# Attention softmax guard: a tighter score bound and two added waits ahead of the GpSimd and VectorE batch loops

A Trainium2 kernel in raw Bass, reviewed for correctness before it was run.

## The reference

~~~python
import numpy as np
import jax
import jax.numpy as jnp
def _softmax(x, axis=-1):
    return jax.nn.softmax(x, axis=axis)
def _gelu(x):
    return jax.nn.gelu(x, approximate=True)
def _silu(x):
    return jax.nn.silu(x)
def _sigmoid(x):
    return jax.nn.sigmoid(x)
def _layernorm(x, axis=-1, eps=1e-05):
    m = jnp.mean(x, axis=axis, keepdims=True)
    v = jnp.var(x, axis=axis, keepdims=True)
    return (x - m) / jnp.sqrt(v + eps)
def _scatter_add(tgt, idx, src, axis=0):
    return tgt.at[idx].add(src)
def _segment_sum(src, seg, n):
    return jax.ops.segment_sum(src, seg, n)
kernel_name = 'mk_seq_postln_d1_jaxref_r4_233e1b'
def setup_inputs(seed: int=0):
    np.random.seed(seed)
    _w = jnp.asarray
    def _L0_attn_setup():
        import jax, jax.numpy as jnp
        import numpy as np
        D_MODEL = 512
        HEADS = 16
        HEAD_DIM = D_MODEL // HEADS
        key = jax.random.key(seed)
        k1, k2, k3 = jax.random.split(key, 3)
        B, S = (1, 512)
        x = jax.random.normal(k1, (B, S, D_MODEL), dtype=jnp.float32)
        Wqkv_w = jax.random.normal(k2, (D_MODEL + 2 * HEAD_DIM, D_MODEL), dtype=jnp.float32) * D_MODEL ** (-0.5)
        Wqkv_b = jnp.zeros((D_MODEL + 2 * HEAD_DIM,), dtype=jnp.float32)
        out_w = jax.random.normal(k3, (D_MODEL, D_MODEL), dtype=jnp.float32) * D_MODEL ** (-0.5)
        out_b = jnp.zeros((D_MODEL,), dtype=jnp.float32)
        return {'x': x, 'Wqkv_w': Wqkv_w, 'Wqkv_b': Wqkv_b, 'out_w': out_w, 'out_b': out_b}
    _L0_attn_in = _L0_attn_setup()
    def _L0_ffn_setup():
        import jax, jax.numpy as jnp
        import numpy as np
        B, S, D, E, FF, TOPK = (4, 512, 512, 8, 128, 2)
        key = jax.random.key(seed)
        k0, k1, k2, k3, k4 = jax.random.split(key, 5)
        x = jax.random.normal(k0, (B, S, D), dtype=jnp.float32)
        router_w = jax.random.normal(k1, (E, D), dtype=jnp.float32) * 0.02
        w1 = jax.random.normal(k2, (E, D, FF), dtype=jnp.float32) * 0.02
        w2 = jax.random.normal(k3, (E, FF, D), dtype=jnp.float32) * 0.02
        w3 = jax.random.normal(k4, (E, D, FF), dtype=jnp.float32) * 0.02
        return {'x': x, 'router_w': router_w, 'w1': w1, 'w2': w2, 'w3': w3}
    _L0_ffn_in = _L0_ffn_setup()
    _d = {'L0_attn_x': _L0_attn_in['x'], 'L0_attn_Wqkv_w': _L0_attn_in['Wqkv_w'], 'L0_attn_Wqkv_b': _L0_attn_in['Wqkv_b'], 'L0_attn_out_w': _L0_attn_in['out_w'], 'L0_attn_out_b': _L0_attn_in['out_b'], 'L0_ffn_router_w': _L0_ffn_in['router_w'], 'L0_ffn_w1': _L0_ffn_in['w1'], 'L0_ffn_w2': _L0_ffn_in['w2'], 'L0_ffn_w3': _L0_ffn_in['w3']}
    _x0 = _d['L0_attn_x']
    _d['L0_attn_x'] = jax.random.normal(jax.random.fold_in(jax.random.key(seed), 1), (2, 2048, 512), dtype=_x0.dtype)
    del _x0
    return _d
def reference(L0_attn_x, L0_attn_Wqkv_w, L0_attn_Wqkv_b, L0_attn_out_w, L0_attn_out_b, L0_ffn_router_w, L0_ffn_w1, L0_ffn_w2, L0_ffn_w3):
    def _L0_attn_ref(x, Wqkv_w, Wqkv_b, out_w, out_b):
        import jax, jax.numpy as jnp
        import numpy as np
        D_MODEL = 512
        HEADS = 16
        HEAD_DIM = D_MODEL // HEADS
        B, S, _ = x.shape
        qkv = jnp.einsum('bsd,ed->bse', x, Wqkv_w) + Wqkv_b
        q = qkv[..., :D_MODEL]
        k = qkv[..., D_MODEL:D_MODEL + HEAD_DIM]
        v = qkv[..., D_MODEL + HEAD_DIM:]
        q = q.reshape(B, S, HEADS, HEAD_DIM)
        scale = 1.0 / np.sqrt(HEAD_DIM)
        scores = jnp.einsum('bqhd,bkd->bhqk', q, k) * scale
        min_val = jnp.finfo(scores.dtype).min
        causal = jnp.tril(jnp.ones((S, S), dtype=bool))
        scores = jnp.where(causal[None, None], scores, min_val)
        attn = jax.nn.softmax(scores, axis=-1)
        ctx = jnp.einsum('bhqk,bkd->bqhd', attn, v)
        ctx = ctx.reshape(B, S, D_MODEL)
        out = jnp.einsum('bsd,ed->bse', ctx, out_w) + out_b
        return out
    def _L0_ffn_ref(x, router_w, w1, w2, w3):
        import jax, jax.numpy as jnp
        import numpy as np
        B, S, D, E, FF, TOPK = (4, 512, 512, 8, 128, 2)
        bsz, seq, dim = x.shape
        num_experts = router_w.shape[0]
        x_flat = x.reshape(-1, dim)
        expert_scores = x_flat @ router_w.T
        top_scores, selected = jax.lax.top_k(expert_scores, TOPK)
        top_scores = jax.nn.softmax(top_scores.astype(jnp.float32), axis=-1).astype(x.dtype)
        flat_expert_idx = selected.reshape(-1)
        num_tokens_per_expert = jnp.bincount(flat_expert_idx, length=num_experts)
        sorted_indices = jnp.argsort(flat_expert_idx, stable=True)
        scatter_indices = sorted_indices // TOPK
        x_gathered = x_flat[scatter_indices]
        scores_sorted = top_scores.reshape(-1)[sorted_indices]
        xb = x_gathered.astype(jnp.bfloat16)
        gs = num_tokens_per_expert.astype(jnp.int32)
        w1b = w1.astype(jnp.bfloat16)
        w2b = w2.astype(jnp.bfloat16)
        w3b = w3.astype(jnp.bfloat16)
        x1 = jax.lax.ragged_dot(xb, w1b, gs)
        x3 = jax.lax.ragged_dot(xb, w3b, gs)
        h = jax.nn.silu(x1) * x3
        routed = jax.lax.ragged_dot(h, w2b, gs).astype(x.dtype)
        weighted = routed * scores_sorted[:, None]
        out_flat = jnp.zeros_like(x_flat).at[scatter_indices].add(weighted)
        return out_flat.reshape(bsz, seq, dim)
    x = L0_attn_x
    x = _layernorm(x + _L0_attn_ref(x, L0_attn_Wqkv_w, L0_attn_Wqkv_b, L0_attn_out_w, L0_attn_out_b), axis=-1)
    x = _layernorm(x + _L0_ffn_ref(x, L0_ffn_router_w, L0_ffn_w1, L0_ffn_w2, L0_ffn_w3), axis=-1)
    return x
_drawn_inputs = setup_inputs
def setup_inputs(seed=0):
    import zlib
    import numpy as np
    out = dict(_drawn_inputs(seed))
    spreads = {'L0_attn_Wqkv_b': (0.0, 0.1), 'L0_attn_out_b': (0.0, 0.1)}
    factors = {'L0_ffn_router_w': 3.723, 'L0_ffn_w1': 3.29, 'L0_ffn_w2': 3.215, 'L0_ffn_w3': 3.214}
    for name, (base, spread) in spreads.items():
        noise = np.random.default_rng([zlib.crc32(name.encode()), seed]).standard_normal(out[name].shape)
        drawn = base * np.exp(spread * noise) if base else spread * noise
        out[name] = jnp.asarray(drawn.astype(out[name].dtype))
    for name, factor in factors.items():
        out[name] = (out[name] * factor).astype(out[name].dtype)
    return out
~~~

## The kernel before

This version passed the check below.

Parts that the change does not touch are left out, as marked.

~~~python
from contextlib import ExitStack, nullcontext
import concourse.bass as bass
from concourse import mybir
F32, F32R, BF16, U32 = mybir.dt.float32, mybir.dt.float32r, mybir.dt.bfloat16, mybir.dt.uint32
ACT, ALU, AX = mybir.ActivationFunctionType, mybir.AluOpType, mybir.AxisListType.X
P = 128
B, S, D = 2, 2048, 512
H, HD = 16, 32
E, FF = 8, 128
EPS = 1e-5
SCALE = HD ** -0.5
BT = 512
NG = S // BT
DC = D // P
TB = BT // P
NQ = S // P
HC = P // HD
HJ = H // HC
W = H * P
HW = W // 2
PAIR = 2 * P
NP = 5
LAG = 2
CLAG = 2
DLAG = 4
DLAG0 = 3
BOUND = 60.0
BOUND_KV = 1e9
EARLY, LATE = range(5), range(5, E)
VCOLS = 1344
TILES = [(q, k) for q in range(NQ) for k in [q] + list(range(q))]
FIRST = [TILES.index((q, q)) for q in range(NQ)]
LAST = [FIRST[q] + q for q in range(NQ)]
NT = len(TILES)
ADDS = NT - NQ
PV_ORDER = [t for q in range(NQ) for t in
            ([FIRST[q] + 1, FIRST[q]] + list(range(FIRST[q] + 2, LAST[q] + 1)) if q % TB
             else range(FIRST[q], LAST[q] + 1))]
def denominators_at(t):
    return [q for q in range(NQ) if LAST[q] + (DLAG0 if q < TB else DLAG) == t]
def adds_until(t):
    return t - TILES[t][0] if t != FIRST[TILES[t][0]] else t - TILES[t][0] + 1
CHUNKS = [[(c, min(BT, (q + 1) * P - c)) for c in range(0, (q + 1) * P, BT)] for q in range(NQ)]
BLOCK_MAXIMA = [sum(H * len(CHUNKS[q]) for q in range(TB * g, TB * (g + 1))) for g in range(NG)]
def build(nc, xT, x, wqkvT, bq, bvk, owT, ob, rT, w1, w2, w3, out):
    ctx = ExitStack()
    with ctx:
        def sb(name, shape, dt=F32):
            return ctx.enter_context(nc.sbuf_tensor(name, shape, dt))
        def sem(name):
            return ctx.enter_context(nc.semaphore(name))
        wq_hi = sb("wq_hi", [P, DC, D + 2 * HD], F32R)
        wq_lo = sb("wq_lo", [P, DC, D + 2 * HD], F32R)
        ow_hi = sb("ow_hi", [P, DC, D], F32R)
        ow_lo = sb("ow_lo", [P, DC, D], F32R)
        rT_sb = sb("rT_sb", [P, DC, HD])
        fold_sel = sb("fold_sel", [P, E])
        w1_sb = sb("w1_sb", [P, E, DC, FF], BF16)
        w3_sb = sb("w3_sb", [P, E, DC, FF], BF16)
        w2_sb = sb("w2_sb", [P, E, D], BF16)
        bq_sb = sb("bq_sb", [P, DC])
        bvk_sb = sb("bvk_sb", [2 * HD, 1])
        ob_sb = sb("ob_sb", [P, D])
        ident = sb("ident", [P, P])
        ones = sb("ones", [P, HD])
        iota8 = sb("iota8", [P, E])
        mhalf = sb("mhalf", [P, TB])
        pick = sb("pick", [P, E], F32R)
        q_hi = sb("q_hi", [P, HJ, BT], F32R)
        q_lo = sb("q_lo", [P, HJ, BT], F32R)
        k_st = sb("k_st", [P, S], F32R)
        v_sb = sb("v_sb", [P, NQ, HD])
        q_st = [sb(f"q_st{i}", [P, H, PAIR], F32R) for i in range(2)]
        prob = [sb(f"prob{i}", [P, W]) for i in range(NP)]
        psum_k = [sb(f"psum_k{i}", [P, W]) for i in range(2)]
        rden = sb("rden", [P, BT])
        ctxn = sb("ctxn", [P, HJ, BT])
        head_pick = sb("head_pick", [P, HC], BF16)
        ones_b = sb("ones_b", [HD, 1], BF16)
        norms = sb("norms", [P, 2])
        top_norms = sb("top_norms", [P, 2])
        kv_top = sb("kv_top", [P, 1])
        verdict = sb("verdict", [P, 3])
        no_shift = sb("no_shift", [P, 1], mybir.dt.int32)
        causal_min = sb("causal_min", [P, P])
        chunk_max = sb("chunk_max", [P, NG])
        row_max = sb("row_max", [P, TB, H])
        minus_max = sb("minus_max", [P, TB, H])
        res = [sb(f"res{i}", [P, TB, D]) for i in range(2)]
        stats = sb("stats", [P, TB, 6])
        mv = sb("mv", [P, TB, 2])
        rstd = sb("rstd", [P, TB])
        rsc = sb("rsc", [P, TB, E])
        top8 = sb("top8", [P, TB, E])
        tidx = sb("tidx", [P, TB, E], U32)
        tix = sb("tix", [P, TB, 2])
        dtop = sb("dtop", [P, TB])
        etop = sb("etop", [P, TB])
        den2 = sb("den2", [P, TB])
        wtop = sb("wtop", [P, TB, 2])
        g01 = sb("g01", [P, TB, 2, E])
        gate = sb("gate", [P, TB, E])
        ghl = sb("ghl", [P, TB, 2 * E])
        gT = sb("gT", [P, BT], F32R)
        pick_f = prob[1][:, 0:E]
        x1T = prob[0][:, :].rearrange("p (c t) -> p c t", c=DC)
        hT = psum_k[0][:, :].bitcast(BF16).rearrange("p (e t) -> p e t", e=E)
        silu = [prob[1][:, i * BT:(i + 1) * BT] for i in range(4)]
        prod = [prob[2][:, i * BT:(i + 1) * BT] for i in range(4)]
        rpart = rden
        x1Tb = prob[3][:, 0:DC * BT // 2].bitcast(BF16).rearrange("p (c t) -> p c t", c=DC)
        squares = psum_k[1][:, 0:HJ * BT // 2].bitcast(BF16).rearrange("p (j t) -> p j t", j=HJ)
        squares_kv = psum_k[1][0:HD, HJ * BT // 2:(HJ + 2) * BT // 2].bitcast(BF16).rearrange("p (n t) -> p n t", n=2)
        vT_sb = psum_k[1][0:HD, (HJ + 2) * BT // 2:(HJ + 4) * BT // 2]
        xT_raw = [res[i][:, :, :].rearrange("p t d -> p (t d)").rearrange("p (c t) -> p c t", c=DC) for i in range(2)]
        stack_rows = q_st[0][:, :, :].rearrange("p h n -> p (h n)").rearrange("p (n c t) -> p n c t", n=2, c=DC)
        xT_hi, xT_lo = stack_rows[:, 0], stack_rows[:, 1]
        wq_raw = [prob[2 + c // 2][:, (c % 2) * (D + 2 * HD):(c % 2 + 1) * (D + 2 * HD)] for c in range(DC)]
        ow_raw = psum_k[0][:, :].rearrange("p (c e) -> p c e", c=DC)
        ctx_hi, ctx_lo = q_hi, q_lo
        sc = ctx.enter_context(nc.psum_tensor("sc", [P, 3, 2, 512], F32))
        LOW = [sc[:, i // 2, i % 2, :] for i in range(6)]
        top = [ctx.enter_context(nc.psum_tensor(f"bank{i}", [P, 512], F32)) for i in (6, 7)]
# ... lines 124 to 127 left out
        ow_high = sem("ow_high")
        ow_low = sem("ow_low")
        weights_in = sem("weights_in")
        experts_in = sem("experts_in")
        const_step = sem("const_step")
        consts_ready = sem("consts_ready")
        pick_ready = sem("pick_ready")
        rT_cleared = sem("rT_cleared")
        xT_in = sem("xT_in")
# ... lines 137 to 196 left out
        GAIN = {
# ... lines 198 to 233 left out
                sp.dma_start(xT_raw[0][:, c, :], xT[0, c * P:(c + 1) * P, 0:BT]).then_inc(first_in[c], 16)
            def load_x(seq, g):
                sp.dma_start(res[g % 2][:, :, :], x[seq, (g % NG) * BT:(g % NG + 1) * BT, :]
                             .rearrange("(t p) d -> p t d", p=P)).then_inc(res_in[g % 2], 16)
            def stack_queries(b, g):
                sp.wait_ge(low_out, count(b, low_out, 5 * (g + 1)))
                for half in range(2):
                    for c in range(HC):
                        for part in range(4):
                            src = (q_hi, q_hi, q_lo, q_lo)[part]
                            sp.dma_start(
                                q_st[half][part * HD:(part + 1) * HD, c * HJ:(c + 1) * HJ, :].bitcast(F32),
                                src[c * HD:(c + 1) * HD, :, half * PAIR:(half + 1) * PAIR].bitcast(F32),
                            ).then_inc(stack_in[half][c], 16)
            sp.wait_ge(first_low, 2 * DC)
            load_x(0, 0)
            stack_queries(0, 0)
            with sp.Fori(0, B) as b:
                def sequence_of(g):
                    return b if g < NG else nc.s_assert_within(
                        b + 1, 1, B - 1, skip_runtime_bounds_check_because="if_more is around it")
                def load_xT(g):
                    sp.dma_start(xT_raw[g % 2], xT[sequence_of(g), :, (g % NG) * BT:(g % NG + 1) * BT]
                                 .rearrange("(c p) t -> p c t", p=P)).then_inc(xT_in, 16)
                def store(g):
                    for t in range(TB):
                        sp.wait_ge(out_ready, count(b, out_ready, TB * g + t + 1))
                        sp.sem_inc(waited_apart, 1)
                        row = g * BT + t * P
                        sp.dma_start(out[b, row:row + P, :], res[g % 2][:, t, :]).then_inc(stored[g % 2], 16)
                for g in range(NG):
                    if g:
                        store(g - 1)
                    with if_more(sp, b, g):
                        if g:
                            sp.wait_ge(stored[(g + 1) % 2], count(b, stored[(g + 1) % 2], 16 * TB * ((g + 1) // 2)))
                            sp.sem_inc(waited_apart, 1)
                        load_xT(g + 1)
                        sp.wait_ge(xT_low, count(b, xT_low, g + 1))
                        sp.sem_inc(waited_apart, 1)
                        load_x(sequence_of(g + 1), g + 1)
                        stack_queries(b, g + 1)
                store(NG - 1)
                sp.wait_ge(stored[(NG - 1) % 2], count(b, stored[(NG - 1) % 2], GAIN[stored[(NG - 1) % 2]]))
                sp.sem_inc(waited_apart, 1)
            sp.wait_ge(stored[0], B * GAIN[stored[0]])
            sp.wait_ge(stored[1], B * GAIN[stored[1]])
        @block.gpsimd
        def _(pool):
            steps = [0]
            def step(ins):
                steps[0] += 1
                ins.then_inc(const_step, 1)
                pool.wait_ge(const_step, steps[0])
            nc.gpsimd.memset(rT_sb[:, :, :], 0.0).then_inc(rT_cleared, 1)
            step(nc.gpsimd.memset(ident[:, :], 0.0))
            step(nc.gpsimd.affine_select(out=ident[:, :], in_=ident[:, :], compare_op=ALU.not_equal, fill=1.0,
                                         base=0, pattern=[[-1, P]], channel_multiplier=1))
            step(nc.gpsimd.memset(pick_f, 0.0))
            for off in (0, E):
                step(nc.gpsimd.affine_select(out=pick_f, in_=pick_f, compare_op=ALU.not_equal,
                                             fill=1.0, base=-off, pattern=[[-1, E]],
                                             channel_multiplier=1))
            for e in range(E):
                step(nc.gpsimd.memset(iota8[:, e:e + 1], float(e)))
            step(nc.gpsimd.memset(ones[:, :], 1.0))
            step(nc.gpsimd.memset(ones_b[:, :], 1.0))
            step(nc.gpsimd.memset(kv_top[:, :], 0.0))
            step(nc.gpsimd.memset(head_pick[:, :], 1.0))
            step(nc.gpsimd.affine_select(out=head_pick[:, :], in_=head_pick[:, :], compare_op=ALU.is_ge, fill=0.0,
                                         base=0, pattern=[[-HD, HC]], channel_multiplier=1))
            step(nc.gpsimd.affine_select(out=head_pick[:, :], in_=head_pick[:, :], compare_op=ALU.is_ge, fill=0.0,
                                         base=HD - 1, pattern=[[HD, HC]], channel_multiplier=-1))
            step(nc.gpsimd.memset(causal_min[:, :], 3e38))
            step(nc.gpsimd.affine_select(out=causal_min[:, :], in_=causal_min[:, :], compare_op=ALU.is_ge,
                                         fill=-3e38, base=0, pattern=[[-1, P]], channel_multiplier=1))
            step(nc.gpsimd.memset(mhalf[:, :], -0.5))
            step(nc.gpsimd.memset(ghl[:, :, :], 0.0))
            step(nc.gpsimd.memset(fold_sel[:, :], 0.0))
            for c in range(HC):
                step(nc.gpsimd.affine_select(out=fold_sel[:, :], in_=fold_sel[:, :], compare_op=ALU.not_equal,
                                             fill=1.0, base=-c * HD, pattern=[[-1, E]], channel_multiplier=1))
            nc.gpsimd.memset(rden[:, :], 0.0).then_inc(consts_ready, 1)
            pool.wait_ge(first_in[DC - 1], 2 * 16)
            for dst, src in ((w1_sb, w1), (w3_sb, w3)):
                for c in range(DC):
                    pool.dma_start(dst[:, :, c, :], src[:, c * P:(c + 1) * P, :].rearrange("e p f -> p e f")).then_inc(experts_in, 16)
            pool.dma_start(w2_sb[:, :, :], w2.rearrange("e f d -> f e d")).then_inc(experts_in, 16)
            def top_of_norms(b, g):
                pool.wait_ge(norms_ready, count(b, norms_ready, g + 1))
                pool.sem_inc(waited_apart, 1)
                nc.gpsimd.partition_all_reduce(top_norms[:, :], norms[:, :], P,
                                               bass.bass_isa.ReduceOp.max).then_inc(top_ready, 1)
            top_of_norms(0, 0)
            pool.wait_ge(weights_in, 3 * 16)
            with pool.Fori(0, B) as b:
                def mask(q):
                    t = FIRST[q]
                    for half in range(2):
                        pool.wait_ge(exped, count(b, exped, 2 * t + half + 1))
                        pool.sem_inc(waited_apart, 1)
                        tile = prob[t % NP][:, half * HW:(half + 1) * HW].rearrange("p (h q) -> p h q", h=H // 2)
                        nc.gpsimd.affine_select(out=tile, in_=tile, compare_op=ALU.is_ge, fill=0.0, base=0,
                                                pattern=[[0, H // 2], [1, P]], channel_multiplier=-1).then_inc(masked, 1)
                def add(t):
                    q, _ = TILES[t]
                    acc, cols = psum_k[q % 2], slice(VCOLS, W)
                    pool.wait_ge(exped, count(b, exped, 2 * (t + 1)))
                    first = prob[(t - 1) % NP] if t - 1 == FIRST[q] else acc
                    if t - 1 == FIRST[q]:
                        pool.wait_ge(masked, count(b, masked, 2 * (q + 1)))
                        if q >= 3:
                            pool.wait_ge(summed, count(b, summed, q - 1))
                    else:
                        pool.wait_ge(add_g, count(b, add_g, adds_until(t) - 1))
                    nc.gpsimd.tensor_tensor(out=acc[:, cols], in0=first[:, cols],
                                            in1=prob[t % NP][:, cols], op=ALU.add).then_inc(add_g, 1)
                def add_bias(g, t):
                    pool.wait_ge(res_in[g % 2], count(b, res_in[g % 2], 16 * (g // 2 + 1)))
                    nc.gpsimd.tensor_tensor(out=res[g % 2][:, t, :], in0=res[g % 2][:, t, :],
                                            in1=ob_sb[:, :], op=ALU.add).then_inc(biased, 1)
                def make_rstd(n):
                    pool.wait_ge(mv_ready, count(b, mv_ready, n))
                    pool.sem_inc(waited_apart, 1)
                    nc.gpsimd.tensor_scalar(rstd[:, :], mv[:, :, 1], EPS, None, ALU.add).then_inc(eps_in, 1)
                    pool.wait_ge(eps_in, count(b, eps_in, n))
                    nc.gpsimd.tensor_tensor(out=rstd[:, :], in0=rstd[:, :], in1=mhalf[:, :],
                                            op=ALU.pow).then_inc(rstd_ready, 1)
                for g in range(NG):
                    for q in range(TB * g, TB * (g + 1)):
                        mask(q)
                        if q == TB * g and g:
                            make_rstd(2 * g)
                        if q % TB and q > 1:
                            add(LAST[q - 1])
                        for t in range(FIRST[q] + 1, LAST[q] + (q % TB == TB - 1)):
                            add(t)
                        for t in ([0], [1], [2, 3], [])[q % TB]:
                            add_bias(g, t)
                    with if_more(pool, b, g):
                        pool.wait_ge(xT_high, count(b, xT_high, g + 1))
                        nc.gpsimd.tensor_tensor(out=xT_lo, in0=xT_raw[(g + 1) % 2],
                                                in1=xT_hi.bitcast(F32), op=ALU.subtract).then_inc(xT_low, 1)
                    make_rstd(2 * g + 1)
                    with if_more(pool, b, g):
                        top_of_norms(b, g + 1)
                make_rstd(2 * NG)
        @block.scalar
        def _(act):
            for c in range(DC):
                act.dma_start(wq_raw[c], wqkvT[c * P:(c + 1) * P, :]).then_inc(first_in[c], 16)
            act.dma_start(bq_sb[:, :], bq).then_inc(biases_in, 16)
            act.dma_start(bvk_sb[:, :], bvk).then_inc(biases_in, 16)
            act.wait_ge(rT_cleared, 1)
            nc.scalar.activation(etop[:, :], rT_sb[:, 0, E:E + TB], ACT.Copy)
            for c in range(DC):
                act.wait_ge(first_in[c], 2 * 16)
                nc.scalar.activation(wq_hi[:, c, :], wq_raw[c], ACT.Copy).then_inc(first_high, 1)
                nc.scalar.activation(xT_hi[:, c, :], xT_raw[0][:, c, :], ACT.Copy).then_inc(first_high, 1)
            act.dma_start(rT_sb[:, :, 0:E], rT.rearrange("(c p) e -> p c e", p=P)).then_inc(weights_in, 16)
            act.dma_start(ob_sb[:, :], ob.rearrange("(a n) -> a n", a=1).broadcast_to([P, D])).then_inc(weights_in, 16)
            act.dma_start(ow_raw, owT.rearrange("(c p) e -> p c e", p=P)).then_inc(weights_in, 16)
            act.wait_ge(biases_in, 2 * 16)
            def split_high_k(b, g):
                act.wait_ge(projected, count(b, projected, 5 * g + 1))
                cols = slice((g % NG) * BT, (g % NG + 1) * BT)
                nc.scalar.activation(vT_sb[:, :], LOW[4][0:HD, :], ACT.Identity, bias=bvk_sb[0:HD, :])
                for part in (0, 2):
                    last = nc.scalar.activation(k_st[part * HD:(part + 1) * HD, cols], LOW[4][HD:2 * HD, :],
                                                ACT.Identity, bias=bvk_sb[HD:2 * HD, :])
                last.then_inc(high_out, 1)
            def square_kv(b, g):
                cols = slice((g % NG) * BT, (g % NG + 1) * BT)
                if g:
                    act.wait_ge(normed, count(b, normed, g))
                act.wait_ge(high_out, count(b, high_out, 5 * g + 1))
                nc.scalar.activation(squares_kv[:, 0, :], vT_sb[:, :], ACT.Square)
                nc.scalar.activation(squares_kv[:, 1, :], k_st[0:HD, cols].bitcast(F32), ACT.Square)
            def split_high_q(b, g, j):
                act.wait_ge(projected, count(b, projected, 5 * g + 2 + j))
                nc.scalar.activation(q_hi[:, j, :], q_bank(g, j), ACT.Identity,
                                     bias=bq_sb[:, j:j + 1]).then_inc(high_out, 1)
            def square_q(b, g, j):
                act.wait_ge(high_out, count(b, high_out, 5 * g + 2 + j))
                ins = nc.scalar.activation(squares[:, j, :], q_hi[:, j, :].bitcast(F32), ACT.Square)
                if j == HJ - 1:
                    ins.then_inc(squared, 1)
            split_high_k(0, 0)
            for j in range(HJ):
                split_high_q(0, 0, j)
            square_kv(0, 0)
# ... lines 425 to 429 left out
            act.wait_ge(const_step, 6)
            nc.scalar.activation(pick[:, :], pick_f, ACT.Copy).then_inc(pick_ready, 1)
            nc.scalar.activation(gT[:, :], rden[:, :], ACT.Copy).then_inc(pick_ready, 1)
            act.wait_ge(pick_ready, 2)
            with act.Fori(0, B) as b:
                def exp_tile(t):
# ... lines 436 to 468 left out
                    act.wait_ge(dtop_ready, count(b, dtop_ready, g + 1))
                    nc.scalar.activation(etop[:, :], dtop[:, :], ACT.Exp).then_inc(etop_ready, 1)
                    for e in range(E):
                        act.wait_ge(up_done, count(b, up_done, E * g + e + 1))
                        if e >= 4:
                            act.wait_ge(prod_done, count(b, prod_done, E * g + e - 3))
                        nc.scalar.activation(silu[e % 4], LOW[2 * (e % 3)], ACT.Silu).then_inc(silu_done, 1)
                        if e == 2:
                            act.wait_ge(gates_turned, count(b, gates_turned, g + 1))
                            nc.scalar.activation(gT[0:2 * E, :], top[0][0:2 * E, :], ACT.Copy).then_inc(gT_ready, 1)
                for g in range(NG):
                    t1 = LAST[TB * g + TB - 1]
                    for t in range(FIRST[TB * g], t1 + 1):
                        exp_tile(t)
                        if t == t1 - 1:
                            split_high_context(g, 0)
                    split_high_context(g, 1)
                    with if_more(act, b, g):
                        split_high_x(g + 1)
                    split_high_context(g, 2)
                    split_high_context(g, TB - 1)
                    with if_more(act, b, g):
                        split_high_k(b, g + 1)
                        square_kv(b, g + 1)
                        for j in range(3):
                            split_high_q(b, g + 1, j)
                            square_q(b, g + 1, j)
                    keep_x1Tb(g)
                    with if_more(act, b, g):
                        split_high_q(b, g + 1, 3)
                        square_q(b, g + 1, 3)
                    finish(g)
        @block.vector
        def _(dve):
            for c in range(DC):
                dve.wait_ge(first_high, 2 * c + 1)
                nc.vector.tensor_tensor(wq_lo[:, c, :], wq_raw[c], wq_hi[:, c, :].bitcast(F32),
                                        ALU.subtract).then_inc(first_low, 1)
                dve.wait_ge(first_high, 2 * c + 2)
                nc.vector.tensor_tensor(xT_lo[:, c, :], xT_raw[0][:, c, :], xT_hi[:, c, :].bitcast(F32),
                                        ALU.subtract).then_inc(first_low, 1)
            dve.wait_ge(consts_ready, 1)
            dve.wait_ge(biases_in, 2 * 16)
            def split_low_k(b, g):
                cols = slice((g % NG) * BT, (g % NG + 1) * BT)
                dve.wait_ge(high_out, count(b, high_out, 5 * g + 1))
                for part in (1, 3):
                    last = nc.vector.scalar_tensor_tensor(
                        out=k_st[part * HD:(part + 1) * HD, cols], in0=LOW[4][HD:2 * HD, :],
                        scalar=bvk_sb[HD:2 * HD, :], in1=k_st[0:HD, cols].bitcast(F32),
                        op0=ALU.add, op1=ALU.subtract)
                last.then_inc(low_out, 1)
            def split_low_q(b, g, j):
                dve.wait_ge(high_out, count(b, high_out, 5 * g + 2 + j))
                nc.vector.scalar_tensor_tensor(
                    out=q_lo[:, j, :], in0=q_bank(g, j), scalar=bq_sb[:, j:j + 1],
                    in1=q_hi[:, j, :].bitcast(F32), op0=ALU.add, op1=ALU.subtract).then_inc(low_out, 1)
            def keep_v(b, g):
                dve.wait_ge(vT_turned, count(b, vT_turned, g + 1))
                nc.vector.tensor_copy(v_sb[:, TB * (g % NG):TB * (g % NG + 1), :],
                                      LOW[5][:, 0:TB * HD].rearrange("p (t d) -> p t d", t=TB)).then_inc(v_ready, 1)
            def fold_norms(b, g):
                dve.wait_ge(normed, count(b, normed, g + 1))
                if g:
                    dve.wait_ge(top_ready, count(b, top_ready, g))
                    dve.sem_inc(waited_apart, 1)
                src = LOW[5]
                nc.vector.reduce_max(norms[:, 0:1], src[:, 0:TB * H], AX)
                nc.vector.reduce_max(norms[:, 1:2], src[:, TB * H:TB * (H + 1)], AX).then_inc(norms_ready, 1)
            def judge(b, g):
                done = [4 * g]
                def guard_link(ins):
                    done[0] += 1
                    ins.then_inc(guard_step, 1)
                    dve.wait_ge(guard_step, count(b, guard_step, done[0]))
                    dve.sem_inc(waited_apart, 1)
                dve.wait_ge(top_ready, count(b, top_ready, g + 1))
                if g % NG:
                    guard_link(nc.vector.tensor_tensor(kv_top[:, :], kv_top[:, :], top_norms[:, 1:2], ALU.max))
                else:
                    guard_link(nc.vector.tensor_copy(kv_top[:, :], top_norms[:, 1:2]))
                guard_link(nc.vector.tensor_tensor(verdict[:, 0:1], kv_top[:, :], top_norms[:, 0:1], ALU.mult))
                guard_link(nc.vector.tensor_scalar(verdict[:, 1:2], verdict[:, 0:1], (BOUND / SCALE) ** 2, None, ALU.is_le))
                guard_link(nc.vector.tensor_scalar(verdict[:, 2:3], kv_top[:, :], BOUND_KV ** 2, None, ALU.is_le))
                nc.vector.tensor_tensor(no_shift[:, :], verdict[:, 1:2], verdict[:, 2:3],
                                        ALU.mult).then_inc(verdict_ready, 1)
            split_low_k(0, 0)
            keep_v(0, 0)
            for j in range(HJ):
                split_low_q(0, 0, j)
            fold_norms(0, 0)
            judge(0, 0)
            dve.wait_ge(ow_high, 1)
            nc.vector.tensor_tensor(ow_lo[:, :, :], ow_raw, ow_hi[:, :, :].bitcast(F32),
                                    ALU.subtract).then_inc(ow_low, 1)
            with dve.Fori(0, B) as b:
                steps = [0]
                def step(ins):
                    steps[0] += 1
                    ins.then_inc(v_step, 1)
                    dve.wait_ge(v_step, count(b, v_step, steps[0]))
                    dve.sem_inc(waited_apart, 1)
                def add(t):
                    q, _ = TILES[t]
                    acc = psum_k[q % 2]
                    dve.wait_ge(exped, count(b, exped, 2 * (t + 1)))
                    first = prob[(t - 1) % NP] if t - 1 == FIRST[q] else acc
                    if t - 1 == FIRST[q]:
                        dve.wait_ge(masked, count(b, masked, 2 * (q + 1)))
                        if q >= 3:
                            dve.wait_ge(summed, count(b, summed, q - 1))
                    else:
                        dve.wait_ge(add_v, count(b, add_v, adds_until(t) - 1))
                    nc.vector.tensor_tensor(acc[:, 0:VCOLS], first[:, 0:VCOLS], prob[t % NP][:, 0:VCOLS],
                                            ALU.add).then_inc(add_v, 1)
                def row_maxima(g):
                    n, done = sum(BLOCK_MAXIMA[:g]), [sum(map(max_steps, range(g)))]
                    def max_link(ins):
                        done[0] += 1
                        ins.then_inc(max_step, 1)
                        dve.wait_ge(max_step, count(b, max_step, done[0]))
                        dve.sem_inc(waited_apart, 1)
                    for q in range(TB * g, TB * (g + 1)):
                        for h in range(H):
                            for i, (start, width) in enumerate(CHUNKS[q]):
                                n += 1
                                dve.wait_ge(max_scored, count(b, max_scored, n))
                                src = LOW[(n - 1) % 4]
                                if i == len(CHUNKS[q]) - 1:
                                    if width > P:
                                        nc.vector.tensor_copy(rden[:, 0:width - P], src[:, 0:width - P])
                                    max_link(nc.vector.tensor_tensor(rden[:, width - P:width], src[:, width - P:width],
                                                                     causal_min[:, :], ALU.min))
                                    src = rden
                                ins = nc.vector.reduce_max(chunk_max[:, i:i + 1], src[:, 0:width], AX)
                                ins.then_inc(max_read, 1)
                                dve.wait_ge(max_read, count(b, max_read, n))
                                dve.sem_inc(waited_apart, 1)
                            max_link(nc.vector.reduce_max(row_max[:, q % TB, h:h + 1],
                                                          chunk_max[:, 0:len(CHUNKS[q])], AX))
                    nc.vector.tensor_scalar(minus_max[:, :, :], row_max[:, :, :], -1.0, None,
                                            ALU.mult).then_inc(max_ready, 1)
                    assert done[0] == sum(map(max_steps, range(g + 1)))
                def guard(g):
                    dve.wait_ge(verdict_ready, count(b, verdict_ready, g + 1))
                    dve.sem_inc(waited_apart, 1)
                    with dve.If(dve.value_load(no_shift[0:1, 0:1]) == 1):
                        dve.sem_inc(max_read, BLOCK_MAXIMA[g])
                        dve.sem_inc(max_step, max_steps(g))
                        dve.sem_inc(max_ready, 1)
                    with dve.Else():
                        row_maxima(g)
                def copy_context(q):
                    dve.wait_ge(pv_done, count(b, pv_done, LAST[q] + 1))
                    at = (q % TB) * P
                    nc.vector.tensor_copy(ctxn[:, :, at:at + P],
                                          top[q % 2][:, :].rearrange("p (j q) -> p j q", j=HJ)).then_inc(ctx_copied, 1)
                def normalise_context(q):
                    if q:
                        dve.wait_ge(ctx_out, count(b, ctx_out, q))
                    dve.wait_ge(summed, count(b, summed, q + 1))
                    nc.vector.reciprocal(rden[:, :], top[q % 2][:, :]).then_inc(rden_ready, 1)
                    dve.wait_ge(rden_ready, count(b, rden_ready, q + 1))
                    at = (q % TB) * P
                    nc.vector.tensor_tensor(ctxn[:, :, at:at + P], ctxn[:, :, at:at + P],
                                            rden[:, :].rearrange("p (j q) -> p j q", j=HJ),
                                            ALU.mult).then_inc(ctx_out, 1)
                def split_low_context(g, t):
                    dve.wait_ge(ctx_high, count(b, ctx_high, TB * g + t + 1))
                    toks = slice(t * P, (t + 1) * P)
                    nc.vector.tensor_tensor(ctx_lo[:, :, toks], ctxn[:, :, toks],
                                            ctx_hi[:, :, toks].bitcast(F32), ALU.subtract).then_inc(ctx_low, 1)
                def residual(g, t, src, done):
                    r = res[g % 2][:, t, :]
                    ins = nc.vector.tensor_tensor(r, src, r, ALU.add)
                    ins.then_inc(done, 1)
                    dve.wait_ge(done, count(b, done, TB * g + t + 1))
                    step(nc.vector.bn_stats(stats[:, t, :], r))
                    return nc.vector.bn_aggr(mv[:, t, :], stats[:, t, :])
                def normalise(g, n, done):
                    dve.wait_ge(rstd_ready, count(b, rstd_ready, n))
                    for t in range(TB):
                        r = res[g % 2][:, t, :]
                        nc.vector.tensor_scalar(r, r, mv[:, t, 0:1], rstd[:, t:t + 1],
                                                ALU.subtract, ALU.mult).then_inc(done, 1)
                def finish_attention(g):
                    for t in range(TB):
                        if t == 3:
                            with if_more(dve, b, g):
                                split_low_k(b, g + 1)
                        dve.wait_ge(outproj, count(b, outproj, TB * g + t + 1))
# ... lines 660 to 752 left out
        def _(pe):
# ... lines 754 to 802 left out
            with pe.Fori(0, B) as b:
# ... lines 804 to 907 left out
                def finish_attention(g):
                    if g == 0:
                        pe.wait_ge(ow_low, 1)
                    project_out(g, 0)
                    project_out(g, 1)
# ... lines 913 to 925 left out
                def route(g):
# ... lines 927 to 930 left out
                    if g == 0:
                        pe.wait_ge(weights_in, 3 * 16)
                        pe.wait_ge(experts_in, (2 * DC + 1) * 16)
                        pe.wait_ge(pick_ready, 2)
                    for c in range(DC):
                        last = nc.tensor.matmul(top[0][c * HD:(c + 1) * HD, :], rT_sb[:, c, :], x1T[:, c, :],
# ... lines 937 to 1003 left out
V_STEPS = NG * (2 * TB + 11)
def max_steps(g):
    return 2 * H * TB
def kernel(L0_attn_x, L0_attn_Wqkv_w, L0_attn_Wqkv_b, L0_attn_out_w, L0_attn_out_b,
# ... lines 1008 to 1028 left out
    args = {n: nc.dram_tensor(f"in_{n}", a.shape, mybir.dt.from_np(a.dtype), kind="ExternalInput").ap()
            for n, a in arrays.items()}
    out = nc.dram_tensor("out_x", (B, S, D), F32, kind="ExternalOutput").ap()
# ... lines 1032 to 1035 left out
~~~

## The change

The kernel skips the row-maximum pass of softmax when a norm bound shows that no score can be large. The revision lowers that bound from 60 to 45, so the unshifted path is used with more headroom in fp32. It also makes GpSimd wait until the low part of the output weights has been taken from `psum_k[0]`, and VectorE wait until ScalarE has read the zeros in `rden`. Both scratch buffers then enter the batch loop with no set-up reader left.

~~~diff
--- before.py
+++ after.py
@@ -23,9 +23,9 @@
 LAG = 2
 CLAG = 2
 DLAG = 4
 DLAG0 = 3
-BOUND = 60.0
+BOUND = 45.0
 BOUND_KV = 1e9
 EARLY, LATE = range(5), range(5, E)
 VCOLS = 1344
 TILES = [(q, k) for q in range(NQ) for k in [q] + list(range(q))]
@@ -325,8 +325,9 @@
                 nc.gpsimd.partition_all_reduce(top_norms[:, :], norms[:, :], P,
                                                bass.bass_isa.ReduceOp.max).then_inc(top_ready, 1)
             top_of_norms(0, 0)
             pool.wait_ge(weights_in, 3 * 16)
+            pool.wait_ge(ow_low, 1)
             with pool.Fori(0, B) as b:
                 def mask(q):
                     t = FIRST[q]
                     for half in range(2):
@@ -560,8 +561,9 @@
             judge(0, 0)
             dve.wait_ge(ow_high, 1)
             nc.vector.tensor_tensor(ow_lo[:, :, :], ow_raw, ow_hi[:, :, :].bitcast(F32),
                                     ALU.subtract).then_inc(ow_low, 1)
+            dve.wait_ge(pick_ready, 2)
             with dve.Fori(0, B) as b:
                 steps = [0]
                 def step(ins):
                     steps[0] += 1
~~~

## The check

The check is the build for the chip, then a run in the instruction-level simulator with its race detector on. The run must end, and the outputs must be finite and agree with the reference within bounds. The ways it can end:

A. it passes
B. a data race: two accesses to the same memory (SBUF, PSUM or DRAM) that nothing orders, a PSUM bank conflict among them
C. a semaphore race: a wait that different increments can meet, or an increment or clear that is not ordered with a wait and can change what the wait sees
D. deadlock or hang: instructions wait on each other for ever, whether the build finds the cycle, the simulator stops, or the run times out
E. NaN or inf turns up in an output or on the way
F. wrong values: finite, but they differ from the reference by more than the check allows
G. a read of memory that was never written or still holds another tile's data, or an access out of bounds
H. the build refuses the kernel: no space, an operand or instruction that the hardware rules do not allow, or a check of the builder such as low-precision accumulation
I. the chip stops the program with an error

## The review, before the run

The change only adds ordering edges and alters one threshold. It can therefore fail by a wait that never completes, by sending the data down another path, or by a new semaphore ambiguity.

**GpSimd, `pool.wait_ge(ow_low, 1)`.** `ow_low` has one visible increment, after VectorE's `ow_lo` subtraction and before the VectorE loop.
- That subtraction needs `judge(0, 0)`, which waits for `top_ready`, and it needs `ow_high` from ScalarE.
- `top_ready` comes from `top_of_norms(0, 0)`, which GpSimd issues above the new wait.
- ScalarE raises `ow_high` before its loop, in lines not shown. GpSimd's first work inside the loop, `mask(0)`, needs `exped` from ScalarE's loop, so ScalarE's set-up cannot depend on GpSimd's loop. No cycle forms.
- The constants and the expert-weight DMAs are also issued above the wait, so PE and VectorE still get them.

**What that wait protects.** `ow_raw` is `psum_k[0]`, and VectorE reads it for `ow_lo`. GpSimd's first write there is `add(4)`, for q = 2, in columns 1344 to 2047. The waits shown for that add, `exped` and `masked`, do not name the VectorE read. The new wait orders the pair. `ow_raw` is loaded once, so one wait outside the loop covers both trips.

**VectorE, `dve.wait_ge(pick_ready, 2)`.** ScalarE raises `pick_ready` exactly twice, for `pick` and for `gT`, and itself waits for 2 just before its loop.
- The `pick` copy needs `const_step` of 6. The five steps on `ident` and `pick_f` come first, so 6 means `pick_f` is finished.
- `rden` is the last GpSimd memset of the set-up, before any new wait.
- ScalarE's visible pre-loop waits need only set-up work, not VectorE's loop. No cycle forms.
- The wait orders ScalarE's read of `rden` before `row_maxima` or `normalise_context` writes it. The first of those had no visible edge to that read.

**Semaphore counts.** Neither semaphore is raised again in the loops shown, and both values are absolute. PE already waits for `ow_low` at 1 and `pick_ready` at 2, so a further waiter takes nothing away. Both increments of `pick_ready` are needed to reach 2, so no other set of increments satisfies it. The loop gains used by `count` do not change.

**Consecutive waits.** GpSimd now has two waits in a row before `Fori`. `add` already issues up to three in a row, and ScalarE already puts a wait directly before its `Fori`. No new instruction form appears.

**The bound.** The test is `kv_top * top_q <= (BOUND / SCALE) ** 2`. The limit is (45 × 5.657)² ≈ 64,800, against about 115,200 before.
- With unit-variance x and weights scaled by 512^-0.5, a 32-wide query has squared norm near 32, and an extreme near 100 over all tokens and heads.
- Even if the k and v squares are summed in one column, that value is near 64, with an extreme near 130.
- The product is about 13,000, a score bound near 20. The biases of spread 0.1 add little.

Every block should still give `no_shift` = 1. The executed branch, the sums and the exponentials stay as they were. The other test, on `BOUND_KV`, is unchanged.

**If the fallback ran.** The If branch adds `BLOCK_MAXIMA[g]`, `max_steps(g)` and 1. `row_maxima` asserts the same step total, so counts agree on both paths. This input should not reach it.

**Shapes, PSUM and space.** No tile, operand, bank or dtype changes. No new read of unwritten memory appears.

The place that deserves the least trust is ScalarE's unshown set-up between `square_kv(0, 0)` and the `pick` copy, since both new waits pass through it. The dependency argument above closes it as far as the code shows. Exposing an older unordered pair is a small residual risk.

Chances: A 94%, B 2%, C 1%, D 1.5%, E 0.2%, F 0.5%, G 0.3%, H 0.4%, I 0.1%.

Forecast: A

## The result

The version passed the check.

## An earlier try

An earlier version of this change failed with a data race:

~~~text
RaceCondition: Single-core race (core 0)
WRITE(rden) without proper synchronization with prior op READ(rden) which is Activation instruction #34, but this WRITE is only synchronized with Activation instructions through #32.
Prior Instruction I-1774 : ACT Activation out=[dt.float32r@gT_set:[[512, 128], [1, 512]]] in=[dt.float32@rden_set:[[512, 128], [1, 512]], 0, 1, 0] func=ActivationFunctionType.Copy  update:S[pick_ready]++1
Current Instruction I-4322 : DVE TensorTensor wait:S[max_scored]>=R[DVE_tmp_4319] out=[dt.float32@rden_set:[[512, 128], [1, 128]]] in=[dt.float32@sc_set:[[3072, 128], [1, 128]], dt.float32@causal_min_set:[[128, 128], [1, 128]]] op=AluOpType.min  update:S[max_step]++1
~~~

From that version to this one:

~~~diff
--- before.py
+++ after.py
@@ -320,18 +320,19 @@
                     pool.dma_start(dst[:, :, c, :], src[:, c * P:(c + 1) * P, :].rearrange("e p f -> p e f")).then_inc(experts_in, 16)
             pool.dma_start(w2_sb[:, :, :], w2.rearrange("e f d -> f e d")).then_inc(experts_in, 16)
             def top_of_norms(b, g):
                 pool.wait_ge(norms_ready, count(b, norms_ready, g + 1))
                 pool.sem_inc(waited_apart, 1)
                 nc.gpsimd.partition_all_reduce(top_norms[:, :], norms[:, :], P,
                                                bass.bass_isa.ReduceOp.max).then_inc(top_ready, 1)
             top_of_norms(0, 0)
             pool.wait_ge(weights_in, 3 * 16)
+            pool.wait_ge(ow_low, 1)
             with pool.Fori(0, B) as b:
                 def mask(q):
                     t = FIRST[q]
                     for half in range(2):
                         pool.wait_ge(exped, count(b, exped, 2 * t + half + 1))
                         pool.sem_inc(waited_apart, 1)
                         tile = prob[t % NP][:, half * HW:(half + 1) * HW].rearrange("p (h q) -> p h q", h=H // 2)
                         nc.gpsimd.affine_select(out=tile, in_=tile, compare_op=ALU.is_ge, fill=0.0, base=0,
                                                 pattern=[[0, H // 2], [1, P]], channel_multiplier=-1).then_inc(masked, 1)
@@ -555,18 +556,19 @@
             split_low_k(0, 0)
             keep_v(0, 0)
             for j in range(HJ):
                 split_low_q(0, 0, j)
             fold_norms(0, 0)
             judge(0, 0)
             dve.wait_ge(ow_high, 1)
             nc.vector.tensor_tensor(ow_lo[:, :, :], ow_raw, ow_hi[:, :, :].bitcast(F32),
                                     ALU.subtract).then_inc(ow_low, 1)
+            dve.wait_ge(pick_ready, 2)
             with dve.Fori(0, B) as b:
                 steps = [0]
                 def step(ins):
                     steps[0] += 1
                     ins.then_inc(v_step, 1)
                     dve.wait_ge(v_step, count(b, v_step, steps[0]))
                     dve.sem_inc(waited_apart, 1)
                 def add(t):
                     q, _ = TILES[t]
~~~

## Which parts matter

Each of these was run through the same check:

- the change without its part at lines 27 to 27 (from `BOUND = 60.0`) of the kernel before: passed the check
- the change without its part at lines 329 to 329 (from `with pool.Fori(0, B) as b:`) of the kernel before: passed the check
- the change without its part at lines 564 to 564 (from `with dve.Fori(0, B) as b:`) of the kernel before: failed with a data race ("RaceCondition: Single-core race (core 0) / WRITE(rden) without proper synchronization with prior op READ(rden) which is Activation instruction #34, but this WRITE is only synchronized with Activation instructions through #32. / Prior Instruction I-1775 : ACT Activation out=[dt.float32r@gT_set:[[512, 128], [1, 512]]] in=[dt.float32@rden_set:[[512, 128], [1, 512]], 0, 1, 0] func=ActivationFunctionType.Copy  update:S[pick_ready]++1")

## Why

The wait that decides the result is `dve.wait_ge(pick_ready, 2)` before the VectorE loop. The scratch tile `rden` has a set-up reader on ScalarE, `nc.scalar.activation(gT[:, :], rden[:, :], ACT.Copy).then_inc(pick_ready, 1)`. In the parts of the loop that are shown, VectorE writes the same tile in `row_maxima` and in `normalise_context`; the alias `rpart` may be written in lines left out.

The earlier try had the lower bound and neither wait. It failed on exactly this pair: the `ALU.min` write into `rden` was synchronized with ScalarE only through #32, and the read of `rden` is #34. Leaving out only the VectorE wait from the present version brings the same race back.

**Why the value 2 is enough.** `pick_ready` is raised twice, first by the copy into `pick`, then by the copy into `gT`. The second increment sits on the instruction that reads `rden`, so reaching 2 means that read is done. A wait for 1 could be met by the `pick` copy alone and would leave the read open (not run). A wait placed after the first fallback pass would come too late (not run).

**Why the threshold matters.** With `BOUND = 60.0` and neither wait, the kernel before passed. With 45 and no VectorE wait it raced inside `row_maxima`. In the code shown that function is called only in the `dve.Else()` of `guard`, so the lower bound brought the fallback into play early in the run.

VectorE had not yet taken any wait that covers ScalarE's loop work. Its `add` waits on `exped`, which ScalarE raises from its loop, after #34, so the racing write came before any such wait.

With the old bound the pair was not reported: either that fallback pass did not run, or it ran only after VectorE had synchronized further. The write in `normalise_context` waits for `summed`. The pass at 60 without the new wait shows that this check did not need the new wait for that write.

**Fallback counts.** For g = 0, four query tiles times 16 heads times one chunk give `BLOCK_MAXIMA[0]` = 64. Two links per tile and head give `max_steps(0)` = 2 × 16 × 4 = 128. The If branch adds the same amounts, and `row_maxima` asserts the step total, so later absolute waits on `max_read`, `max_step` and `max_ready` hold on either path; PE's side, which raises `max_scored`, is not shown. The pass at 45 agrees with this.

**GpSimd wait.** `pool.wait_ge(ow_low, 1)` makes the order explicit between VectorE's read of `ow_raw`, which is `psum_k[0]`, and GpSimd's `add(4)`. Tiles 3 to 5 belong to q = 2, and `add(4)` is the first GpSimd add into that buffer. The version without this wait passed, so under this check the pair is ordered some other way or is never flagged. A candidate is a chain through VectorE's guard and ScalarE's exponentials, but lines 436 to 468 are left out.

**No deadlock.** ScalarE's set-up up to `pick_ready` ends before its loop, and GpSimd issues all its constants and `top_of_norms(0, 0)` before its new wait. The run ended.

**Not settled.** The evidence does not say how many blocks take the fallback at 45, or why the norm product exceeds that limit. The matmul that forms the norms is in lines left out. The GpSimd wait without the VectorE wait was run at 45 and raced; the fallback at 60 with forced large scores was not run.

## On a chip

No chip run is shown. The new VectorE order rests on an increment attached to the ScalarE instruction itself, which the Trainium skill's page "PSUM — Partial Sum Buffer" says fires on completion. The same page says a sequencer-only increment does not wait for earlier engine work to finish, so a `dve.sem_inc` alone would not cover the `psum_k[0]` pair.

## The review in hindsight

The forecast was right. The step that decided it was the pairing of `rden`'s reader and writers: "The wait orders ScalarE's read of `rden` before `row_maxima` or `normalise_context` writes it. The first of those had no visible edge to that read." The earlier try and the run without that wait both name this very pair.

There is one real flaw. The review says "Every block should still give `no_shift` = 1" and "This input should not reach it." The runs contradict this. With 45 and no VectorE wait a write in `row_maxima` raced, and with 60 and no wait nothing did, so the threshold changed which branch ran.

The review took extremes for the squared norms from the input distribution and assumed that `norms` holds just those sums. The matmul that fills `LOW[5]` is left out, so the code could not confirm the figure, and the estimate should have stayed open. The diff gave a hint: a lower bound arrives together with a wait for a tile whose writer in the fallback has no visible edge to the set-up read.

The fallback therefore deserved the least trust, more than ScalarE's set-up chain. The review did check that both branches leave equal counts, and the pass at 45 agrees with that check.

On GpSimd, the review said the new wait orders the pair. It does, but the run without it also passed.

## What to carry to other kernels

When a threshold selects a branch at run time, changing the threshold can expose races in code that earlier passes never exercised at that point, so check the newly reachable branch as new code. For each scratch tile used in set-up, list its last set-up reader on each engine and every first writer in the loop on every branch, aliases included, and find the wait that joins each such pair. If the wait counts a semaphore with several increments, require a value that cannot be reached without the reader's own increment, that of a later compute instruction or a drain on the reader's engine, or that of another engine which had itself waited for one of these. A pass with one wait left out shows only that this check does not need it.
